# A change to a kernel

A Trainium2 kernel in raw Bass for eight cores. Each change is traced through the code before it is run; then its result is given, and at the end why.

## The inputs

The reference program's inputs, by name, type and shape, before any split over the cores:

~~~text
L0_attn_x: float32 [2, 2048, 256]
L0_attn_wq: float32 [256, 256]
L0_attn_bq: float32 [256]
L0_attn_wu: float32 [256, 256]
L0_attn_bu: float32 [256]
L0_ffn_ln_gamma: float32 [256]
L0_ffn_ln_beta: float32 [256]
L0_ffn_fc1_q: int32 [256, 1024]
L0_ffn_fc1_scales: float32 [2, 1024]
L0_ffn_fc1_bias: float32 [1024]
L0_ffn_fc2_q: int32 [1024, 256]
L0_ffn_fc2_scales: float32 [8, 256]
L0_ffn_fc2_bias: float32 [256]
~~~

## The kernel

This version passes the check below. Parts that the changes do not touch are left out, as marked.

~~~python
from contextlib import ExitStack
import numpy as np
import concourse.bass as bass
import concourse.mybir as mybir
F32 = mybir.dt.float32
F32R = mybir.dt.float32r
I32 = mybir.dt.int32
ALU = mybir.AluOpType
ACT = mybir.ActivationFunctionType
AX = mybir.AxisListType
NCORES = 8
P = 128
EMB = 256
HD = 16
CH = EMB // HD
ROWS = 512
GROUPS = ROWS // P
EH = EMB // P
PLACES = CH // EH
F = 1024
FC = F // P
EPS = 1e-5
SCALE = float(EMB) ** -0.5
BOUND_LIMIT = 60.0
EXACT_INTEGER = 4096.0
LARGEST_EXP = 85.0
RSQRT_GUESS = float(0x5F3759DF + 0x40000000 - 0x00400000)
QT = 512
QS = P * CH // QT
VW = 32
K_ROWS = 4 * HD
COPIES = P // K_ROWS
LATER = GROUPS - 1
WARM = (14, 4, 18)
REST_STEPS = (9, 7, 9)
RING = 6
SCORE_SLOTS = 3
CHUNKS = GROUPS * CH
HALVES = 2 * CHUNKS
NEWTON = 3
KEYS0, TURN_Q, TURN_H, TURN_X, TOP, FC1, FC2 = 0, 3, 5, 7, 9, 10, 10 + EH * FC
SIDE = FC2 + EH * FC
PROJECT_FROM = 4
FIRST_SIDE = 1
def pe_order():
    steps = [(range(0, 2), False, range(0), False)]
    for t in range(CHUNKS):
        steps.append((range(min(2 * t + 2, HALVES), min(2 * t + 4, HALVES)), True, range(t, t + 1), False))
    return steps
STEPS = pe_order()
def side_order():
    places, unit, projected = {}, 0, 0
    for i, (halves, before, chunks, behind) in enumerate(STEPS):
        for behind_chunks, wanted, weighed in ((False, before, chunks.start), (True, behind, chunks.stop)):
            g, c = divmod(weighed - 1, CH)
            if not wanted or weighed <= FIRST_SIDE or weighed - 1 >= CHUNKS - 1 or (c < 1 and g) or c > CH - 2:
                continue
            if projected < g and c >= PROJECT_FROM:
                places[i, behind_chunks] = ("project", projected), weighed - 1, halves.stop - 1
                projected += 1
            elif unit < SIDE:
                places[i, behind_chunks] = unit, weighed - 1, halves.stop - 1
                unit += 1
    assert unit == SIDE and projected == GROUPS - 1
    return places
SIDE_PLACES = side_order()
SIDE_AT = {unit: weighed for unit, weighed, _ in SIDE_PLACES.values() if unit in range(SIDE)}
SCORED_AT = {unit: half for unit, _, half in SIDE_PLACES.values()}
ORDER_OF_SIDES = [unit for unit, _, _ in SIDE_PLACES.values()]
SIDES_BEFORE_PROJECT = [ORDER_OF_SIDES.index(("project", g)) - g for g in range(GROUPS - 1)]
HEAD_OF_SIDE = [(SIDE_AT[n] - 1) // CH for n in range(SIDE)]
WEIGHED_BEFORE = {n: chunks.start for halves, _, chunks, _ in STEPS for n in halves}
for n in range(RING, HALVES):
    assert (n - RING) // 2 < WEIGHED_BEFORE[n]
def build_program():
    nc = bass.Bass("TRN2", target_bir_lowering=False, num_devices=NCORES)
    def dram(name, shape, dt=F32, kind="ExternalInput"):
        return nc.dram_tensor(name, shape, dt, kind=kind).ap()
    n_columns = 5 * EH + FC + FC * EH + EH * FC
    x_rows = dram("x_rows", [GROUPS, P, EMB])
    x_cols = dram("x_cols", [EH, P, ROWS])
    wq_t = dram("wq_t", [P, EH, EMB])
    wu_t = dram("wu_t", [P, EH, EMB])
    fc1_q = dram("fc1_q", [P, EH * F], I32)
    fc2_q = dram("fc2_q", [P, FC * EMB], I32)
    columns = dram("columns", [P, n_columns])
    bq_row = dram("bq_row", [1, EMB])
    out_cols = dram("out_cols", [EH, P, ROWS], kind="ExternalOutput")
    with ExitStack() as ctx:
        def sb(name, shape, dt=F32):
            return ctx.enter_context(nc.sbuf_tensor(name, shape, dt))
        def sem(name):
            return ctx.enter_context(nc.semaphore(name))
        with ExitStack() as early:
            w1_again = early.enter_context(nc.sbuf_tensor("w1_again", [P, EH * F], I32))
            w2_again = early.enter_context(nc.sbuf_tensor("w2_again", [P, FC * EMB], I32))
            w_lo = early.enter_context(nc.sbuf_tensor("w_lo", [P, FC * EMB], F32R))
            w1_int = early.enter_context(nc.sbuf_tensor("w1_int", [P, EH * F], I32))
            w2_int = early.enter_context(nc.sbuf_tensor("w2_int", [P, FC * EMB], I32))
            key_rows = early.enter_context(nc.sbuf_tensor("key_rows", [P, CH, 2 * COPIES, 2, HD], F32R))
            query_rows = early.enter_context(nc.sbuf_tensor("query_rows", [P, CH, 2, 2, HD], F32R))
            q0_hi = early.enter_context(nc.sbuf_tensor("q0_hi", [P, CH, HD], F32R))
            q0_lo = early.enter_context(nc.sbuf_tensor("q0_lo", [P, CH, HD], F32R))
        ring = sb("ring", [P, RING, 2 * QT])
        y_hi = sb("y_hi", [P, FC, ROWS], F32R)
        y_lo = sb("y_lo", [P, FC, ROWS], F32R)
        keys = sb("keys", [P, GROUPS, CH, P], F32R)
        queries = sb("queries", [P, GROUPS, PLACES, P], F32R)
        values = sb("values", [P, GROUPS, CH, VW])
        x_in = sb("x_in", [P, GROUPS, EMB])
        xT = sb("xT", [P, EH, ROWS])
        xn = sb("xn", [P, GROUPS, EMB])
        hn = sb("hn", [P, GROUPS, EMB])
        x_half = sb("x_half", [P, EH, ROWS])
        hT = sb("hT", [P, EH, ROWS])
        hT_hi = sb("hT_hi", [P, EH, ROWS], F32R)
        hT_lo = sb("hT_lo", [P, EH, ROWS], F32R)
        wq_sb = sb("wq_sb", [P, EH, EMB])
        wu_sb = sb("wu_sb", [P, EH, EMB])
        w1_hi = sb("w1_hi", [P, EH * F], F32R)
        w2_hi = sb("w2_hi", [P, FC * EMB], F32R)
        cols = sb("cols", [P, n_columns])
        bq_sb = sb("bq_sb", [1, EMB])
        q_hi = sb("q_hi", [P, LATER, EH, P], F32R)
        q_lo = sb("q_lo", [P, LATER, EH, P], F32R)
        q_rows = sb("q_rows", [P, GROUPS, EMB])
        columns_bc = sb("columns_bc", [P, 2, EMB])
        own_diag = sb("own_diag", [P, LATER, P])
        q_sq = sb("q_sq", [P, GROUPS, EMB])
        y_pre = sb("y_pre", [P, 3, ROWS])
        u = sb("u", [P, EH, ROWS])
        b2_half = sb("b2_half", [P, EH])
        s2_quarter = sb("s2_quarter", [P, EH, FC])
        ident = sb("ident", [P, P])
        ones = sb("ones", [P, P])
        minus_ones = sb("minus_ones", [P, P])
        ones_r = sb("ones_r", [2, P], F32R)
        warm_exp = sb("warm_exp", [P, 1])
        stats = sb("stats", [P, GROUPS, 6])
        ln_mv = sb("ln_mv", [P, GROUPS, 2])
        ln_half = sb("ln_half", [P, 2 * GROUPS])
        ln_rstd = sb("ln_rstd", [P, 2 * GROUPS])
        ln_tmp = sb("ln_tmp", [P, 2 * GROUPS])
        length2 = sb("length2", [P, GROUPS, CH])
        own_top = sb("own_top", [P, GROUPS])
        head_top = sb("head_top", [P, GROUPS])
        shift = sb("shift", [P, GROUPS])
        w_top = sb("w_top", [P, 2])
        excess = sb("excess", [P, 3])
        excess_top = sb("excess_top", [P, 1])
        excess_all = sb("excess_all", [1, 1])
        wide = sb("wide", [1, 1], I32)
        rden = sb("rden", [P, QT // VW])
        res = sb("res", [P, 2, EH, P])
        acc_T = sb("acc_T", [P, QT])
        attn = sb("attn", [P, EH, P])
        attn_T = sb("attn_T", [P, EH, P])
        y_tanh = [x_in[:, 2 * b:2 * b + 2, :].rearrange("p g e -> p (g e)") for b in range(2)]
        y = [xn[:, 2 * b:2 * b + 2, :].rearrange("p g e -> p (g e)") for b in range(2)]
        s_cols = hT[:, :, :].rearrange("p h n -> p (h n)").rearrange("p (g h n) -> p g h n", h=EH, n=P)
        half_max = q_hi[:, 0, 0, :].bitcast(F32).rearrange("p (t h) -> p t h", h=2)
        row_max = q_hi[:, 0, 1, 0:CHUNKS].bitcast(F32)
        neg = q_hi[0:CHUNKS, 1, 0, :].bitcast(F32)
        neg_hi = q_lo[0:CHUNKS, 0, 0, :]
        neg_lo = q_lo[0:CHUNKS, 0, 1, :]
        gate = hn[:, :, :].rearrange("p g e -> p (g e)").rearrange("p (h n) -> p h n", h=EH)
        gate_den = q_sq[:, :, :].rearrange("p g e -> p (g e)").rearrange("p (h n) -> p h n", h=EH)
        at = 0
        def column(n):
            nonlocal at
            at += n
            return cols[:, at - n:at]
        bq_c, bu_c, gamma_c, beta_c, b2_c = (column(EH) for _ in range(5))
        b1_c = column(FC)
        s1_c = column(FC * EH).rearrange("p (f k) -> p f k", k=EH)
        s2_c = column(EH * FC)
        scores_ps = ctx.enter_context(nc.psum_tensor("scores", [P, SCORE_SLOTS * 2 * QT], F32))
        accs_ps = ctx.enter_context(nc.psum_tensor("accs", [P, 2 * QT], F32))
        score_ps = [scores_ps[:, i * 2 * QT:(i + 1) * 2 * QT] for i in range(SCORE_SLOTS)]
        acc_ps = [accs_ps[:, 0:QT], accs_ps[:, QT:2 * QT]]
        bank = [scores_ps[:, i * QT:(i + 1) * QT] for i in range(2 * SCORE_SLOTS)]
        x_loaded = [sem(f"x_loaded{g}") for g in range(GROUPS)]
        wq_loaded = sem("wq_loaded")
        cols_loaded = sem("cols_loaded")
        w_loaded = [sem("w1_loaded"), sem("w2_loaded")]
        late_loaded = sem("late_loaded")
        bq_loaded = sem("bq_loaded")
        ident_ready = sem("ident_ready")
        ones_ready = sem("ones_ready")
        ones_r_ready = sem("ones_r_ready")
        value_ones_ready = sem("value_ones_ready")
        x0_cols_loaded = sem("x0_cols_loaded")
        x_cols_loaded = sem("x_cols_loaded")
        minus_ones_ready = sem("minus_ones_ready")
        bc_in_psum = sem("bc_in_psum")
        bc_saved = sem("bc_saved")
        raw_in_psum = sem("raw_in_psum")
        centred = sem("centred")
        ln_step = [sem("ln_first_step"), sem("ln_rest_step")]
        xn_ready = sem("xn_ready")
        hn_ready = sem("hn_ready")
        q_rows_ready = sem("q_rows_ready")
        q0_hi_ready = sem("q0_hi_ready")
        q0_lo_ready = sem("q0_lo_ready")
        key_hi_spread = [sem("key_hi_first_spread"), sem("key_hi_rest_spread")]
        key_lo_spread = [sem("key_lo_first_spread"), sem("key_lo_rest_spread")]
        query_hi_spread = sem("query_hi_spread")
        query_lo_spread = sem("query_lo_spread")
        query_bank_turned = sem("query_bank_turned")
        key_bank_turned = sem("key_bank_turned")
        queries0_ready = [sem("queries0_first_ready"), sem("queries0_rest_ready")]
        keys0_ready = sem("keys0_ready")
        q_hi_ready = sem("q_hi_ready")
        q_lo_ready = sem("q_lo_ready")
        stacked = [None] + [sem(f"stacked{g}") for g in range(1, GROUPS)]
        q_sq_ready = sem("q_sq_ready")
        values_ready = sem("values_ready")
        length2_ready = sem("length2_ready")
        own_top_ready = sem("own_top_ready")
        own_diag_ready = sem("own_diag_ready")
        tops_in_psum = sem("tops_in_psum")
        head_top_ready = sem("head_top_ready")
        shift_ready = sem("shift_ready")
        neg_ready = sem("neg_ready")
        neg_whole_ready = sem("neg_whole_ready")
        shift_stacked = sem("shift_stacked")
        hT_hi_ready = sem("hT_hi_ready")
        hT_lo_ready = sem("hT_lo_ready")
        w_hi_ready = sem("w_hi_ready")
        w_lo_ready = sem("w_lo_ready")
        side_in_psum = sem("side_in_psum")
        side_free = sem("side_free")
        y_tanh_ready = sem("y_tanh_ready")
        y_ready = sem("y_ready")
        y_hi_ready = sem("y_hi_ready")
        y_lo_ready = sem("y_lo_ready")
        halves_ready = sem("halves_ready")
        clamped_ready = sem("clamped_ready")
        exp_u_ready = sem("exp_u_ready")
        gate_den_ready = sem("gate_den_ready")
        gate_rec_ready = sem("gate_rec_ready")
        gate_ready = sem("gate_ready")
        excess_ready = sem("excess_ready")
        check_in_psum = sem("check_in_psum")
        wide_ready = sem("wide_ready")
        scored = sem("scored")
        exped = sem("exped")
        pv_done = sem("pv_done")
# ... lines 249 to 263 left out
        def rows_of(g):
            return slice(g * P, (g + 1) * P)
        def side_count(again, n):
            return SIDE + n - FC1 + 1 if again else n + 1
        def group_count(again, g):
            return again * GROUPS + g
        def shift_rows(g):
            return (y_hi if g < 2 else y_lo)[0:2, (g % 2) * FC // 2:(g % 2 + 1) * FC // 2, :]\
                .rearrange("r f n -> r (f n)").rearrange("r (c b n) -> r b c n", b=COPIES, n=P)
        STACKS = 2 * COPIES * 4
        def s_place(g, h):
            return acc_ps[g % 2][:, h * P:(h + 1) * P] if g < GROUPS - 1 else bank[h][:, 0:P]
# ... lines 276 to 280 left out
        FIRST_KEYS, REST_KEYS = slice(0, 4), slice(4, CH)
        def spread_keys(part, which):
            return key_rows[:, which, :, part, :]
        def row_part(part, which):
            n = which.stop - which.start
            return (q0_hi, q0_lo)[part][:, which, :].bitcast(F32).unsqueeze(2).to_broadcast([P, n, 2 * COPIES, HD])
        @block.sync
        def _(sp):
# ... lines 289 to 295 left out
            def stack(g, part, key_place, query_place):
                flat = part[:, g - 1, :, :].bitcast(F32)
                for copy in range(COPIES):
                    for place in key_place:
                        start = copy * K_ROWS + place * HD
                        sp.dma_start(keys[start:start + HD, g, :, :].bitcast(F32)
                                     .rearrange("d (c h) n -> d c (h n)", h=EH),
                                     flat.rearrange("p h n -> p (h n)")).then_inc(stacked[g], 16)
                    for place in query_place:
                        start = copy * K_ROWS + place * HD
                        sp.dma_start(queries[start:start + HD, g, :, :].bitcast(F32), flat[:, copy, :])\
                            .then_inc(stacked[g], 16)
# ... lines 308 to 312 left out
            def store(again):
                for g in range(GROUPS):
                    if g < GROUPS - 1:
                        sp.wait_ge(res_ready, again * (GROUPS - 1) + g + 1)
                    else:
                        sp.wait_ge(last_res_ready, EH * (again + 1))
                    sp.dma_start(out_cols[:, :, rows_of(g)].rearrange("h p n -> p h n"), res[:, g % 2, :, :])\
                        .then_inc(stored[g % 2], 16)
            def stack_shift(row, tile):
                for half, shifts in enumerate((y_hi, y_lo)):
                    sp.dma_start(shifts[row:row + 1, :, :].bitcast(F32).rearrange("p f n -> p (f n)"),
                                 tile[half * CHUNKS // 2:(half + 1) * CHUNKS // 2, :].bitcast(F32)).then_inc(shift_stacked, 16)
            store(0)
            sp.wait_ge(wide_ready, 1)
# ... lines 327 to 339 left out
        def _(pool):
# ... lines 341 to 349 left out
            def square(g):
                pool.wait_ge(values_ready, g + 1)
                pool.tensor_tensor(q_sq[:, g, :].rearrange("p (c d) -> p c d", d=HD), values[:, g, :, 0:HD],
                                   values[:, g, :, 0:HD], ALU.mult).then_inc(q_sq_ready, 1)
            def round_weights(n):
                pool.wait_ge(w_loaded[n], 16)
                pool.tensor_scalar((w1_hi, w2_hi)[n][:, :], (w1_int, w2_int)[n][:, :], -128.0, 1.0,
                                   ALU.add, ALU.mult).then_inc(w_hi_ready, 1)
# ... lines 358 to 369 left out
            def normalise_rows(dst, first, done):
                for g in range(GROUPS):
                    pool.tensor_scalar(dst[:, g, :], x_in[:, g, :], ln_mv[:, g, 0:1], ln_rstd[:, first + g:first + g + 1],
                                       ALU.subtract, ALU.mult).then_inc(done, 1)
# ... lines 374 to 376 left out
            for h in range(EH):
                pool.wait_ge(side_free, side_count(0, TURN_H + h))
                pool.tensor_scalar(hT_hi[:, h, :], hT[:, h, :], 1.0, 0.0, ALU.mult, ALU.add).then_inc(hT_hi_ready, 1)
                pool.wait_ge(hT_hi_ready, h + 1)
# ... lines 381 to 399 left out
            def finish(again):
                for g in range(GROUPS - 1):
                    n = group_count(again, g)
                    pool.wait_ge(s_saved, EH * (n + 1))
                    if again * 2 + g >= 2:
                        pool.wait_ge(stored[g % 2], 16 * (again * 2 + g // 2))
                    pool.tensor_tensor(res[:, g % 2, :, :], s_cols[:, g, :, :], gate[:, :, rows_of(g)], ALU.mult)\
                        .then_inc(gated, 1)
                    pool.wait_ge(gated, again * (GROUPS - 1) + g + 1)
                    pool.tensor_tensor(res[:, g % 2, :, :], res[:, g % 2, :, :], xT[:, :, rows_of(g)], ALU.add)\
                        .then_inc(res_ready, 1)
# ... lines 411 to 422 left out
        def _(act):
# ... lines 424 to 441 left out
            def tanh(again, f):
                n = again * FC + f
                act.wait_ge(side_free, side_count(again, FC1 + EH * f + EH - 1))
                if n >= 2:
                    act.wait_ge(y_ready, n - 1)
                act.activation(y_tanh[f % 2], y_pre[:, f % 3, :], ACT.Tanh, scale=0.5).then_inc(y_tanh_ready, 1)
            def exp_u(again, h):
                act.wait_ge(clamped_ready, again * EH + h + 1)
                act.activation(gate_den[:, h, :], gate_den[:, h, :], ACT.Exp, scale=-1.0).then_inc(exp_u_ready, 1)
            def exponential(again, n):
                g = n // (2 * CH)
                if not again and n % (2 * CH) == 0:
                    act.wait_ge(shift_ready, min(g, 1) + 1)
                act.wait_ge(scored, again * HALVES + n + 1)
                act.activation(ring[:, n % RING, :], score_ps[n % SCORE_SLOTS], ACT.Exp,
                               bias=0.0 if again else shift[:, g:g + 1], scale=SCALE).then_inc(exped, 1)
            for n in range(HALVES):
                exponential(0, n)
                for f in range(FC):
# ... lines 461 to 467 left out
            with act.If(is_wide):
                for f in range(FC):
                    tanh(1, f)
                for h in range(EH):
                    exp_u(1, h)
                for n in range(HALVES):
                    exponential(1, n)
        @block.vector
        def _(dve):
# ... lines 477 to 508 left out
            def centre(g):
                dve.wait_ge(bc_saved, 1)
                dve.wait_ge(raw_in_psum, g + 1)
                dve.scalar_tensor_tensor(out=q_rows[:, g, :], in0=minus_w_sum, scalar=ln_mv[:, g, 0:1], in1=raw_ps[g],
                                         op0=ALU.mult, op1=ALU.add).then_inc(centred, 1)
            def scaled(out, g, layout):
                return dve.scalar_tensor_tensor(out=out, in0=q_rows[:, g, :].rearrange(layout, h=EH, d=HD),
                                                scalar=ln_rstd[:, g:g + 1], in1=bq_bc.rearrange(layout, h=EH, d=HD),
                                                op0=ALU.mult, op1=ALU.add)
# ... lines 518 to 559 left out
            def lengths(g):
                dve.wait_ge(q_sq_ready, g + 1)
                dve.tensor_reduce(length2[:, g, :], q_sq[:, g, :].rearrange("p (c d) -> p c d", d=HD), AX.X, ALU.add)\
                    .then_inc(length2_ready, 1)
            def own_tops(first, last):
                dve.wait_ge(length2_ready, last)
                dve.tensor_reduce(own_top[:, first:last], length2[:, first:last, :], AX.X, ALU.max).then_inc(own_top_ready, 1)
                dve.wait_ge(own_top_ready, min(first, 1) + 1)
                for g in range(first, last):
                    dve.tensor_scalar(own_diag[:, max(g - 1, 0), :], ident[:, :], own_top[:, g:g + 1], None, ALU.mult)\
                        .then_inc(own_diag_ready, 1)
            def head_shifts(first, last, source):
                dve.tensor_reduce(head_top[:, first:last], source.rearrange("p (g n) -> p g n", n=P), AX.X, ALU.max)\
                    .then_inc(head_top_ready, 1)
                dve.wait_ge(head_top_ready, min(first, 1) + 1)
                dve.tensor_scalar(shift[:, first:last], head_top[:, first:last], -SCALE, None, ALU.mult)\
                    .then_inc(shift_ready, 1)
# ... lines 577 to 596 left out
            def bank_of(again, n):
                return acc_ps[1 if again else (HEAD_OF_SIDE[n] + 1) % 2]
            def save_keys0(i):
                dve.wait_ge(side_in_psum, KEYS0 + i)
                dve.tensor_copy(keys[:, 0, i * 4:(i + 1) * 4, :].rearrange("p c n -> p (c n)"), key_bank[i])\
                    .then_inc(keys0_ready, 1)
                dve.wait_ge(keys0_ready, i + 1)
                dve.sem_inc(side_free, 1)
            def split_q(i):
                n, first, last = TURN_Q + i, (0, 2)[i], (2, 3)[i]
                part = bank_of(0, n)[:, 0:(last - first) * EMB].rearrange("p (g h n) -> p g h n", h=EH, n=P)
                dve.wait_ge(side_in_psum, n + 1)
                dve.tensor_copy(q_hi[:, first:last, :, :], part).then_inc(q_hi_ready, 1)
                dve.wait_ge(q_hi_ready, i + 1)
                dve.tensor_tensor(q_lo[:, first:last, :, :], part, q_hi[:, first:last, :, :].bitcast(F32), ALU.subtract)\
                    .then_inc(q_lo_ready, 1)
                dve.wait_ge(q_lo_ready, i + 1)
                dve.sem_inc(side_free, 1)
            def halve_scales():
                dve.wait_ge(cols_loaded, 16)
                dve.tensor_scalar(b2_half[:, :], b2_c, 0.5, None, ALU.mult).then_inc(halves_ready, 1)
                dve.tensor_scalar(s2_quarter[:, :, :].rearrange("p h f -> p (h f)"), s2_c, 0.25, None, ALU.mult)\
                    .then_inc(halves_ready, 1)
            def turn_x(h):
                n = TURN_X + h
                dve.wait_ge(halves_ready, 2)
                dve.wait_ge(side_in_psum, n + 1)
                dve.tensor_scalar(x_half[:, h, :], bank_of(0, n), b2_half[:, h:h + 1], None, ALU.add).then_inc(side_free, 1)
            def turn_h(h):
                n = TURN_H + h
                dve.wait_ge(side_in_psum, n + 1)
                dve.tensor_scalar(hT[:, h, :], bank_of(0, n), gamma_c[:, h:h + 1], beta_c[:, h:h + 1],
                                  ALU.mult, ALU.add).then_inc(side_free, 1)
            def fc1_sum(again, f, k):
                n, m = FC1 + EH * f + k, again * FC + f
                dve.wait_ge(side_in_psum, side_count(again, n))
                pre = y_pre[:, f % 3, :]
                if k == 0:
                    if m >= 3:
                        dve.wait_ge(y_ready, m - 2)
                    dve.tensor_scalar(pre, bank_of(again, n), s1_c[:, f, 0:1], b1_c[:, f:f + 1], ALU.mult, ALU.add)\
                        .then_inc(side_free, 1)
                else:
                    dve.wait_ge(side_free, side_count(again, n - 1))
                    dve.scalar_tensor_tensor(out=pre, in0=bank_of(again, n), scalar=s1_c[:, f, 1:2], in1=pre,
                                             op0=ALU.mult, op1=ALU.add).then_inc(side_free, 1)
            def hidden(again, f):
                m = again * FC + f
                dve.wait_ge(y_tanh_ready, m + 1)
                if m >= 2:
                    dve.wait_ge(y_lo_ready, m - 1)
                dve.scalar_tensor_tensor(out=y[f % 2], in0=y_tanh[f % 2], scalar=1.0, in1=y_pre[:, f % 3, :],
                                         op0=ALU.add, op1=ALU.mult).then_inc(y_ready, 1)
            def add_z(again, h, f):
                n = FC2 + FC * h + f
                dve.wait_ge(side_in_psum, side_count(again, n))
                if f == 0:
                    dve.wait_ge(side_free, TURN_X + h + 1)
                else:
                    dve.wait_ge(side_free, side_count(again, n - 1))
                dve.scalar_tensor_tensor(out=u[:, h, :], in0=bank_of(again, n), scalar=s2_quarter[:, h, f:f + 1],
                                         in1=(u if f else x_half)[:, h, :], op0=ALU.mult, op1=ALU.add).then_inc(side_free, 1)
            def clamp_u(again, h):
                dve.wait_ge(side_free, side_count(again, FC2 + FC * (h + 1) - 1))
                dve.tensor_scalar(gate_den[:, h, :], u[:, h, :], LARGEST_EXP, -LARGEST_EXP, ALU.min, ALU.max)\
                    .then_inc(clamped_ready, 1)
            def gate_reciprocal(again, h, g):
                dve.wait_ge(gate_den_ready, again * EH + h + 1)
                dve.reciprocal(gate[:, h, rows_of(g)], gate_den[:, h, rows_of(g)]).then_inc(gate_rec_ready, 1)
# ... lines 666 to 715 left out
            def excesses(part):
                if part < 2:
                    dve.wait_ge(w_hi_ready, part + 1)
                    dve.tensor_reduce(w_top[:, part:part + 1], (w1_hi, w2_hi)[part][:, :].bitcast(F32), AX.X, ALU.max,
                                      apply_absolute_value=True).then_inc(excess_ready, 1)
                    return
                dve.wait_ge(length2_ready, GROUPS)
# ... lines 723 to 729 left out
            def side(n):
# ... lines 731 to 738 left out
                elif n == TOP:
                    dve.wait_ge(side_in_psum, n + 1)
                    head_shifts(1, GROUPS, bank_of(0, n)[:, 0:LATER * P])
                    dve.wait_ge(shift_ready, 2)
                    dve.sem_inc(side_free, 1)
                elif n < FC2:
                    fc1_sum(0, *divmod(n - FC1, EH))
                else:
                    add_z(0, *divmod(n - FC2, FC))
                if FC1 + EH + 1 <= n < FC1 + EH * (FC + 1) + 1 and (n - FC1 - 1) % EH == 0:
                    hidden(0, (n - FC1 - 1) // EH - 1)
                if n + 1 < len(REST_STEPS):
                    for _ in range(REST_STEPS[n + 1]):
                        next(rest)
                if n == len(REST_STEPS) - 1:
                    for _ in rest:
                        pass
# ... lines 756 to 762 left out
                if n >= FC2 and (n - FC2 + 1) % FC == 0:
                    clamp_u(0, (n - FC2) // FC)
            def side_at(i, behind):
                if (i, behind) in SIDE_PLACES:
                    what = SIDE_PLACES[i, behind][0]
                    if what in range(SIDE):
                        side(what)
                    else:
                        save_s(0, what[1])
            for i, (_, _, chunks, _) in enumerate(STEPS):
                side_at(i, False)
                for t in chunks:
                    g, c = divmod(t, CH)
                    if c == CH - 1 and g < GROUPS - 1:
                        normalise(0, g)
                        if g < 2:
                            excesses(g)
                    for q in range(GROUPS):
                        if t == SIDE_AT[FC2 + FC] + 2 + q:
                            gate_reciprocal(0, 0, q)
                        if t == SIDE_AT[SIDE - 1] + 2:
                            gate_reciprocal(0, 1, q)
                side_at(i, True)
            normalise(0, GROUPS - 1)
            dve.wait_ge(check_in_psum, 1)
            dve.tensor_reduce(excess_all[:, :], acc_ps[0][0:1, 0:P], AX.X, ALU.max).then_inc(excess_ready, 1)
            dve.wait_ge(excess_ready, 7)
            dve.tensor_scalar(wide[:, :], excess_all[:, :], 1.0, None, ALU.is_gt).then_inc(wide_ready, 1)
            save_s(0, GROUPS - 1)
            dve.wait_ge(wide_ready, 1)
            is_wide = dve.value_load(wide[0:1, 0:1])
            with dve.If(is_wide):
                def rest_of_weights(n):
                    dve.wait_ge(w_loaded[n], 32)
                    dve.scalar_tensor_tensor(out=w_lo[:, :], in0=(w1_again, w2_again)[n][:, :], scalar=-128.0,
                                             in1=(w1_hi, w2_hi)[n][:, :].bitcast(F32), op0=ALU.add, op1=ALU.subtract)\
                        .then_inc(w_lo_ready, 1)
                rest_of_weights(0)
                for f in range(FC):
                    for k in range(EH):
                        fc1_sum(1, f, k)
                    hidden(1, f)
                rest_of_weights(1)
                for h in range(EH):
                    for f in range(FC):
                        add_z(1, h, f)
                    clamp_u(1, h)
                for h in range(EH):
                    for g in range(GROUPS):
                        gate_reciprocal(1, h, g)
                for t in range(CHUNKS):
                    for h in range(2):
                        dve.wait_ge(rowmax_scored, 2 * t + h + 1)
                        dve.tensor_reduce(half_max[:, t, h:h + 1], score_ps[h][:, :], AX.X, ALU.max)\
                            .then_inc(rowmax_reduced, 1)
                dve.wait_ge(rowmax_reduced, 2 * CHUNKS)
                dve.tensor_reduce(row_max[:, :], half_max[:, :, :], AX.X, ALU.max).then_inc(row_max_ready, 1)
                dve.wait_ge(row_max_turned, 1)
                dve.tensor_scalar(neg_hi[:, :], score_ps[2][0:CHUNKS, 0:P], -1.0, None, ALU.mult).then_inc(neg_ready, 1)
                dve.tensor_scalar(neg[:, :], score_ps[2][0:CHUNKS, 0:P], -1.0, None, ALU.mult).then_inc(row_max_turned, 1)
                dve.wait_ge(row_max_turned, 2)
                dve.wait_ge(neg_ready, 1)
                dve.tensor_tensor(neg_lo[:, :], neg[:, :], neg_hi[:, :].bitcast(F32), ALU.subtract).then_inc(neg_ready, 1)
                for g in range(GROUPS):
                    normalise(1, g)
                    save_s(1, g)
        @block.tensor
        def _(pe):
            def turn_q(g, place):
                for h in range(EH):
                    mm = pe.transpose(place[:, h * P:(h + 1) * P], q_rows[:, g, h * P:(h + 1) * P], ident[:, :])
                return mm
            def keep_warm(place, times):
                for _ in range(times):
                    pe.transpose(place[:, 0:P], ident[:, :], ident[:, :])
            def turn_queries0(i):
                for c in range(4 * i, 4 * i + 4):
                    mm = pe.transpose(query_bank[i][:, (c % 4) * P:(c % 4 + 1) * P], query_rows[:, 2 * c:2 * c + 2, :, :, :]
                                      .bitcast(F32).rearrange("p c l r d -> p (c l r d)"), ident[:, :])
                mm.then_inc(query_bank_turned, 1)
            def turn_keys0(i):
                for t in range(4 * i, 4 * i + 4):
                    mm = pe.transpose(key_bank[i][:, (t % 4) * P:(t % 4 + 1) * P], key_rows[:, t, :, :, :].bitcast(F32)
                                      .rearrange("p r l d -> p (r l d)"), ident[:, :])
                return mm
            def head_tops(first, last, place):
                mm = pe.matmul(place, ones[:, :], own_diag[:, 0:last - first, :].rearrange("p g n -> p (g n)"),
                               start=True, stop=True)
                return mm
            pe.wait_ge(ident_ready, 2)
            keep_warm(accs_ps, WARM[0])
            pe.wait_ge(minus_ones_ready, 1)
            pe.wait_ge(wq_loaded, 16)
            for k in range(EH):
                pe.matmul(bc_ps[:, 0:EMB], minus_ones[:, :], wq_sb[:, k, :], start=(k == 0), stop=(k == EH - 1))
            pe.wait_ge(ones_ready, 1)
            pe.wait_ge(bq_loaded, 16)
            pe.matmul(bc_ps[:, EMB:2 * EMB], ones[0:1, :], bq_sb[:, :], start=True, stop=True).then_inc(bc_in_psum, 1)
            def raw(g):
                for k in range(EH):
                    mm = pe.matmul(raw_ps[g], xT[:, k, rows_of(g)], wq_sb[:, k, :], start=(k == 0), stop=(k == EH - 1))
                mm.then_inc(raw_in_psum, 1)
            pe.wait_ge(x0_cols_loaded, 16)
            raw(0)
            pe.wait_ge(x_cols_loaded, 16)
            for g in range(1, GROUPS):
                raw(g)
            keep_warm(bank[4], WARM[1])
            pe.wait_ge(key_hi_spread[0], 1)
            pe.wait_ge(key_lo_spread[0], 1)
            turn_keys0(0).then_inc(key_bank_turned, 1)
            pe.wait_ge(query_lo_spread, 1)
            pe.wait_ge(query_hi_spread, 1)
            turn_queries0(0)
            turn_queries0(1)
            pe.wait_ge(own_diag_ready, 1)
            head_tops(0, 1, top0_ps).then_inc(tops_in_psum, 1)
            def side(again, n):
                place = acc_ps[1 if again else (HEAD_OF_SIDE[n] + 1) % 2]
                done = side_count(again, n)
                if not again and HEAD_OF_SIDE[n]:
                    g = HEAD_OF_SIDE[n]
                    if HEAD_OF_SIDE[n - 1] < g:
                        pe.wait_ge(acc_turned, EH * g)
                    if n == SIDES_BEFORE_PROJECT[g - 1]:
                        pe.wait_ge(s_saved, EH * g)
                def side_is_free():
                    if n:
                        pe.wait_ge(side_free, done - 1)
                if again:
                    w1, w2 = [w_lo, w_lo, w1_hi, w1_hi], [w_lo, w_lo, w2_hi, w2_hi]
                    parts = [1, 0, 1, 0]
                else:
                    w1, w2, parts = [w1_hi] * 2, [w2_hi] * 2, [1, 0]
                if n < TURN_Q:
                    if n == KEYS0:
                        pe.wait_ge(key_hi_spread[1], 1)
                        pe.wait_ge(key_lo_spread[1], 1)
                        pe.wait_ge(centred, GROUPS)
                    side_is_free()
                    mm = turn_keys0(n - KEYS0 + 1)
                elif n < TURN_H:
                    groups = ((1, 2), (3,))[n - TURN_Q]
                    pe.wait_ge(q_rows_ready, groups[-1])
                    side_is_free()
                    for i, g in enumerate(groups):
                        mm = turn_q(g, place[:, i * EMB:(i + 1) * EMB])
                elif n < TOP:
                    rows, ready, h = (hn, hn_ready, n - TURN_H) if n < TURN_X else (xn, xn_ready, n - TURN_X)
                    pe.wait_ge(ready, GROUPS)
                    side_is_free()
                    for g in range(GROUPS):
                        mm = pe.transpose(place[:, g * P:(g + 1) * P], rows[:, g, h * P:(h + 1) * P], ident[:, :])
                elif n == TOP:
                    pe.wait_ge(own_diag_ready, GROUPS)
                    side_is_free()
                    mm = head_tops(1, GROUPS, place[:, 0:LATER * P])
                elif n < FC2:
                    f, k = divmod(n - FC1, EH)
                    if n == FC1:
                        pe.wait_ge(hT_hi_ready, EH)
                        pe.wait_ge(hT_lo_ready, EH)
                        pe.wait_ge(w_hi_ready, 1)
                    side_is_free()
                    for i, (w, lo) in enumerate(zip(w1, parts)):
                        mm = pe.matmul(place, w[:, k * F + f * P:k * F + (f + 1) * P], (hT_hi, hT_lo)[lo][:, k, :],
                                       start=(i == 0), stop=(i == len(parts) - 1))
                else:
                    h, f = divmod(n - FC2, FC)
                    if n == FC2:
                        pe.wait_ge(w_hi_ready, 2)
                    pe.wait_ge(y_hi_ready, again * FC + f + 1)
                    pe.wait_ge(y_lo_ready, again * FC + f + 1)
                    side_is_free()
                    for i, (w, lo) in enumerate(zip(w2, parts)):
                        mm = pe.matmul(place, w[:, f * EMB + h * P:f * EMB + (h + 1) * P], (y_hi, y_lo)[lo][:, f, :],
                                       start=(i == 0), stop=(i == len(parts) - 1))
                mm.then_inc(side_in_psum, 1)
            def score(target, t, h, shifted):
                g, c = divmod(t, CH)
                for b in range(COPIES):
                    half = slice(b * K_ROWS, (b + 1) * K_ROWS)
                    mm = pe.matmul(target[:, b * QT:(b + 1) * QT], keys[half, g, c, :],
                                   queries[half, g, 4 * h:4 * h + 4, :].rearrange("p c n -> p (c n)"),
                                   start=True, stop=not shifted)
                if shifted:
                    for b in range(COPIES):
                        mm = pe.matmul(target[:, b * QT:(b + 1) * QT], ones_r[:, :], shift_rows(g)[:, b, 4 * h:4 * h + 4, :],
                                       start=False, stop=True)
                return mm
            def score_half(again, n):
                t, h = divmod(n, 2)
                g, c = divmod(t, CH)
                if not again and g == 0:
                    if c % 4 == 0 and h == 0:
                        pe.wait_ge(keys0_ready, c // 4 + 1)
                    if t == 0:
                        pe.wait_ge(queries0_ready[h], 1)
                    if n == 1:
                        pe.wait_ge(head_top_ready, 1)
                elif not again and c == 0 and h == 0:
                    pe.wait_ge(stacked[g], 16 * STACKS)
                if n >= SCORE_SLOTS:
                    pe.wait_ge(exped, again * HALVES + n - SCORE_SLOTS + 1)
                score(score_ps[n % SCORE_SLOTS], t, h, again).then_inc(scored, 1)
            def weigh(again, t):
                g, c = divmod(t, CH)
                if c == 0:
                    if not again:
                        pe.wait_ge(values_ready, g + 1)
                        if g == 0:
                            pe.wait_ge(value_ones_ready, 1)
                            pe.wait_ge(centred, GROUPS)
                        pe.wait_ge(side_free, len([n for n in SIDE_AT if SIDE_AT[n] <= t]))
                    n = group_count(again, g)
                    if n >= 2:
                        pe.wait_ge(s_saved, EH * (n - 1))
                pe.wait_ge(exped, again * HALVES + 2 * t + 2)
                for q in range(QS):
                    mm = pe.matmul(acc_ps[g % 2][q * VW:(q + 1) * VW, :], values[:, g, c, :],
                                   ring[:, (2 * t + q // 2) % RING, q % 2 * QT:(q % 2 + 1) * QT], start=(c == 0), stop=(c == CH - 1),
                                   skip_group_check=True)
                if c == CH - 1:
                    mm.then_inc(pv_done, 1)
            def project(again, g):
                pe.wait_ge(late_loaded, 16)
                n = group_count(again, g)
                if g < GROUPS - 1:
                    if not again:
                        pe.wait_ge(side_free, SIDES_BEFORE_PROJECT[g])
                    pe.wait_ge(attn_T_ready, EH * (n + 1))
                    for h in range(EH):
                        for k in range(EH):
                            mm = pe.matmul(s_place(g, h), wu_sb[:, k, h * P:(h + 1) * P], attn_T[:, k, :],
                                           start=(k == 0), stop=(k == EH - 1))
                    mm.then_inc(s_in_psum, EH)
                else:
                    for k in range(EH):
                        pe.wait_ge(attn_T_ready, EH * n + k + 1)
                        for h in range(EH):
                            mm = pe.matmul(s_place(g, h), wu_sb[:, k, h * P:(h + 1) * P], attn_T[:, k, :],
                                           start=(k == 0), stop=(k == EH - 1))
                            if k == EH - 1:
                                mm.then_inc(s_in_psum, 1)
            def side_at(again, i, behind):
                if (i, behind) in SIDE_PLACES:
                    what = SIDE_PLACES[i, behind][0]
                    if what not in range(SIDE):
                        project(again, what[1])
                    elif not again:
                        side(again, what)
            def attention(again):
                for i, (halves, _, chunks, _) in enumerate(STEPS):
                    for n in halves:
                        score_half(again, n)
                    side_at(again, i, False)
                    for t in chunks:
                        weigh(again, t)
                    side_at(again, i, True)
                if not again:
                    pe.wait_ge(side_free, SIDE)
                    pe.wait_ge(s_saved, EH * (GROUPS - 1))
                    pe.wait_ge(excess_ready, 6)
                    pe.transpose(acc_ps[0][0:1, 0:P], excess_top[:, :], ident[:, :]).then_inc(check_in_psum, 1)
                keep_warm(score_ps[2], WARM[2])
                project(again, GROUPS - 1)
            attention(0)
            pe.wait_ge(wide_ready, 1)
            is_wide = pe.value_load(wide[0:1, 0:1])
            with pe.If(is_wide):
                pe.wait_ge(s_saved, EH * GROUPS)
                pe.wait_ge(w_lo_ready, 1)
                for n in range(FC1, FC2):
                    side(1, n)
                pe.wait_ge(w_lo_ready, 2)
                for n in range(FC2, SIDE):
                    side(1, n)
                for t in range(CHUNKS):
                    for h in range(2):
                        if t:
                            pe.wait_ge(rowmax_reduced, 2 * t + h - 1)
                        score(score_ps[h], t, h, False).then_inc(rowmax_scored, 1)
                pe.wait_ge(row_max_ready, 1)
                pe.transpose(score_ps[2][0:CHUNKS, 0:P], row_max[:, :], ident[:, :]).then_inc(row_max_turned, 1)
                pe.wait_ge(ones_r_ready, 1)
                pe.wait_ge(shift_stacked, 16 * 4)
                pe.wait_ge(side_free, side_count(1, SIDE - 1))
                attention(1)
    return nc
def kernel(L0_attn_x, L0_attn_wq, L0_attn_bq, L0_attn_wu, L0_attn_bu, L0_ffn_ln_gamma, L0_ffn_ln_beta,
           L0_ffn_fc1_q, L0_ffn_fc1_scales, L0_ffn_fc1_bias, L0_ffn_fc2_q, L0_ffn_fc2_scales, L0_ffn_fc2_bias):
    from concourse.bass_utils import run_bass_kernel_spmd
    def halves(a):
        return np.asarray(a).reshape(-1, P).T
    def by_place(a):
        a = np.asarray(a)
        return a.reshape(a.shape[:-1] + (EH, PLACES, HD)).swapaxes(-1, -2).reshape(a.shape)
    shape = L0_attn_x.shape
    x = np.asarray(L0_attn_x).reshape(NCORES, ROWS, EMB)
    wq_t = by_place(np.asarray(L0_attn_wq).T).reshape(EH, P, EMB).transpose(1, 0, 2)
    wu_t = np.asarray(L0_attn_wu).T.reshape(EH, 2, EH, 2, HD, EMB).transpose(1, 0, 3, 4, 2, 5).reshape(P, EH, EMB)
    fc1_q = np.asarray(L0_ffn_fc1_q).reshape(EH, P, F).transpose(1, 0, 2).reshape(P, EH * F)
    fc2_q = np.asarray(L0_ffn_fc2_q).reshape(FC, P, EMB).transpose(1, 0, 2).reshape(P, FC * EMB)
    s1 = np.asarray(L0_ffn_fc1_scales).reshape(EH, FC, P).transpose(2, 1, 0).reshape(P, FC * EH)
    s2 = np.asarray(L0_ffn_fc2_scales).reshape(FC, EH, P).transpose(2, 1, 0).reshape(P, EH * FC)
    columns = np.concatenate([halves(by_place(L0_attn_bq)), halves(L0_attn_bu), halves(L0_ffn_ln_gamma),
                              halves(L0_ffn_ln_beta), halves(L0_ffn_fc2_bias), halves(L0_ffn_fc1_bias), s1, s2], axis=1)
    shared = {"wq_t": wq_t, "wu_t": wu_t, "fc1_q": fc1_q, "fc2_q": fc2_q, "columns": columns,
              "bq_row": by_place(L0_attn_bq).reshape(1, EMB)}
    shared = {name: np.ascontiguousarray(a) for name, a in shared.items()}
    in_maps = []
    for core in range(NCORES):
        in_maps.append({"x_rows": np.ascontiguousarray(x[core].reshape(GROUPS, P, EMB)),
                        "x_cols": np.ascontiguousarray(x[core].T.reshape(EH, P, ROWS)), **shared})
    nc = build_program()
    done = run_bass_kernel_spmd(nc, in_maps, core_ids=list(range(NCORES)))
    rows = [done.results[core]["out_cols"].reshape(EMB, ROWS).T for core in range(NCORES)]
    return np.ascontiguousarray(np.concatenate(rows, axis=0).reshape(shape))
~~~

## The check

Each version is built for the chip and then run in the instruction-level simulator with its race detector on. The run must end, and the outputs must be finite and agree with the reference within bounds. A version can fail by a data race, a semaphore race, a deadlock, NaN or inf, wrong values, a read of memory that it has not written, or a refusal by the build. The simulator fills memory that was never written with NaN and refuses most reads of bytes that still belong to an earlier tile. The race detector takes semaphore waits and drains, with what follows from them, as order. Queue order serves between TensorE's matmuls and transposes, except in the row-tile case below; on another engine it does not order a compute instruction's write after an earlier compute instruction's read, whatever the distance. It also counts as data races, when nothing orders them, two engines on one PSUM bank and 32-partition quadrant, reads included; two matmuls from different row tiles of one tiling mode into one bank and quadrant; and two Pool instructions in which different Q7 cores both read or both write the same 16 partitions, the cores being counted from each operand's start partition. A wait on an engine's compute instruction covers its earlier compute instructions. Most reads of SBUF or PSUM bytes last written under another tensor's name are refused, padding included.

## Change 1, to the kernel above

~~~diff
--- before.py
+++ after.py
@@ -42,10 +42,14 @@
 SIDE = FC2 + EH * FC
 PROJECT_FROM = 4
 FIRST_SIDE = 1
+FULL_PERIODS = range(2, 11)
 def pe_order():
-    steps = [(range(0, 2), False, range(0), False)]
-    for t in range(CHUNKS):
-        steps.append((range(min(2 * t + 2, HALVES), min(2 * t + 4, HALVES)), True, range(t, t + 1), False))
+    steps, half, t = [(range(0, SCORE_SLOTS), False, range(0), False)], SCORE_SLOTS, 0
+    for period in range(-(-CHUNKS // 3)):
+        full = period in FULL_PERIODS
+        for halves, before, chunks, behind in ((2, full, 1, True), (3, full, 2, False), (1, False, 0, not full)):
+            steps.append((range(half, min(half + halves, HALVES)), before, range(t, min(t + chunks, CHUNKS)), behind))
+            half, t = steps[-1][0].stop, steps[-1][2].stop
     return steps
 STEPS = pe_order()
 def side_order():
~~~

### Trace

1. The single hunk adds `FULL_PERIODS = range(2, 11)` and rewrites `pe_order()`. Each period of three chunks now becomes three steps that score 2, 3 and 1 halves and weigh 1, 2 and 0 chunks, with side units before or behind the weighs. Through `STEPS` this moves `SIDE_PLACES`, `SIDE_AT`, `HEAD_OF_SIDE`, `SIDES_BEFORE_PROJECT` and `WEIGHED_BEFORE`. It therefore shifts accesses to `ring`, `score_ps`, `acc_ps` and `keys`, and waits on `keys0_ready`, `side_free`, `side_in_psum` and `s_saved`. No buffer or shape changes.

2. Do the steps cover everything? The opening step is halves 0..2. Period p begins at half 6p+3 and chunk 3p. Period 0 gives halves 3,4 with chunk 0; halves 5,6,7 with chunks 1,2; half 8 with none. Period 20 reaches half 127 in its second step, and its third is empty. Period 21 has only chunk 63. All 128 halves and 64 chunks appear once.

3. Does the ring assertion hold? Half 6p+4 needs chunk 3p-1 weighed, and start is 3p. Half 6p+7 needs chunk 3p, and start is 3p+1. Half 6p+8 needs chunk 3p+1, and start is 3p+3. `assert (n - RING) // 2 < WEIGHED_BEFORE[n]` passes. Each weigh 3p+2 needs halves through 6p+5, and 6p+7 is already scored.

4. Does `assert unit == SIDE and projected == GROUPS - 1` hold? SIDE is 10+16+16 = 42. Period 0's first step has behind=True with weighed 1, dropped by `weighed <= FIRST_SIDE`. Its third step has weighed 3, so unit 0 goes there. Period 1 gives units 1,2; periods 2 to 4 give 3..11; period 5 gives 12, its weighed-16 places being dropped by `c > CH - 2`. Periods 6 to 10 give 13..26 and project 0; 11 to 15 give 27..34 and project 1; 16 to 20 give 35..41 and project 2. That is 42 units and three projects, so the module loads.

5. Are the accumulator banks still guarded? `weigh` at t=16 waits for `side_free` 13 (units 0..12), at t=32 for 27, at t=48 for 35. Those units are all issued earlier on the tensor queue. `SIDES_BEFORE_PROJECT` is [16, 29, 37], and units 16, 29 and 37 have heads 1, 2 and 3, so `if n == SIDES_BEFORE_PROJECT[g - 1]` meets each. Unit 13 is the first of head 1 and waits for `acc_turned`. These close.

6. Are the first head's keys ready when scored? `score_half` has `if c % 4 == 0 and h == 0: pe.wait_ge(keys0_ready, c // 4 + 1)`. Half 8 is t=4, c=4, h=0, so it waits for 2. `save_keys0(i)` increments `keys0_ready` once, after `dve.wait_ge(side_in_psum, KEYS0 + i)`. For i=1 it needs `side_in_psum` 1, which the tensor engine raises at the end of unit 0, `mm = turn_keys0(n - KEYS0 + 1)` with argument 1.

7. Where is unit 0 on the tensor queue? In `attention` the order is `score_half` for the halves, `side_at(..., False)`, the weighs, `side_at(..., True)`. Period 0's third step has halves range(8, 9) and unit 0 behind. Half 8 is thus issued before unit 0. In the old order unit 0 sat in the step with halves 6,7, before half 8, so the wait was satisfiable.

8. Could another increment raise `keys0_ready` to 2? The only printed increment is in `save_keys0`, whose own `dve.wait_ge(keys0_ready, i + 1)` fits one increment per call. The body of the vector `side` is partly left out, but bank 1's keys cannot exist before `turn_keys0(1)`, and `turn_keys0(0)` is the only turn outside the side units. The Trainium skill's overview says that each engine has its own instruction stream and that engines synchronize only through semaphores, so nothing carries the tensor queue past this wait. The vector engine sits in `save_keys0(1)`, the scalar engine at `scored` 9, and the tensor engine at half 8.

9. Does something fail earlier? Halves 0..7 use c=0..3, covered by `keys0_ready` 1. Half 4 now precedes weigh 0 but waits for `exped` 2 before reusing slot 1. Halves 0..3 keep their old order. No earlier fault appears.

10. The cycle in steps 6 to 8 holds on every schedule: half 8 waits on keys that only a later tensor instruction turns. Left-out lines might use `SCORED_AT` in a build assertion, but nothing printed shows one. The forecast is a deadlock during the first head.

Verdict before the run: it deadlocks (chance of passing: 3 in 100).

### Result

The version deadlocked.

~~~text
DeadlockException: Deadlock detected!
simulate(): machine quiescent with 5 timeline(s) still parked — deadlock:
  Core 0: PE waits for DVE, DVE waits for PE.
  The program has branches, so an instruction said to be still to come may never run.
  Core 0: PE is stuck at I-1925 (EventSemaphore, just before kernel.py:949): keys0_ready (Sem138) is 1 and must be >= 2. DVE I-986 (TensorCopy, kernel.py:605) would add 1, but comes 1 instruction after I-985, where DVE is stuck; 2 more instructions would add to it.
  Core 0: DVE is stuck at I-985 (EventSemaphore, just before kernel.py:605): side_in_psum (Sem159) is 0 and must be >= 1. PE I-1935 (Matmult, kernel.py:849) would add 1, but comes 10 instructions after I-1925, where PE is stuck; 73 more instructions would add to it.
  Core 0: SP is stuck at I-54 (EventSemaphore, just before kernel.py:305): q_hi_ready (Sem139) is 0 and must be >= 1. DVE I-1032 (TensorCopy, kernel.py:613) would add 1, but comes 47 instructions after I-985, where DVE is stuck; 1 more instruction would add to it.
  Core 0: ACT is stuck at I-352 (EventSemaphore, just before kernel.py:460): scored (Sem174) is 8 and must be >= 9. PE I-1928 (Matmult, kernel.py:949) would add 1, but comes 3 instructions after I-1925, where PE is stuck; 247 more instructions would add to it.
  Core 0: PL is stuck at I-159 (EventSemaphore, just before kernel.py:371): q_rows_ready (Sem125) is 0 and must be >= 1. DVE I-1019 (TensorScalarPtr, kernel.py:561) would add 1, but comes 34 instructions after I-985, where DVE is stuck; 2 more instructions would add to it.
~~~

## Trying a fix

Steps 6 to 8 found it: PE at 1925 needs `keys0_ready` 2, DVE at 985 needs `side_in_psum` 1 from PE's later 1935. The culprit is `(1, False, 0, not full)`; its side unit must follow weigh 3p+2 but precede half 6p+8.

~~~diff
--- before.py
+++ after.py
@@ -48,5 +48,5 @@
     for period in range(-(-CHUNKS // 3)):
         full = period in FULL_PERIODS
-        for halves, before, chunks, behind in ((2, full, 1, True), (3, full, 2, False), (1, False, 0, not full)):
+        for halves, before, chunks, behind in ((2, full, 1, True), (3, full, 2, not full), (1, False, 0, False)):
             steps.append((range(half, min(half + halves, HALVES)), before, range(t, min(t + chunks, CHUNKS)), behind))
             half, t = steps[-1][0].stop, steps[-1][2].stop
~~~

Unit 0 now follows weigh 2 and precedes half 8; units 1 and 2 precede halves 16 and 24. Unit numbering, `SIDE_AT`, `HEAD_OF_SIDE` and the vector order stay the same, so both assertions still hold. Only `SCORED_AT` falls by one for moved units, all outside the FC1 range except early ones. Left-out lines that read it, and a later fault hidden by the first deadlock, remain the risks, but a pass is likely. Chance of passing: 82 in 100.

The patched version passed the check.

The run confirms that the cycle is gone; it was not run on a chip. The patch cures it, but ten periods give up scoring half 6p+8 ahead of a side place. "must follow weigh 3p+2 but precede half 6p+8" overstates: only period 0 needs the second part, and the first keeps the change's placement. "except early ones" is false: no moved unit is in the FC1 range, 10 to 25. Uses of `SCORED_AT` were guessed.

## Why change 1 failed

A wait can be met only if its producer is not queued, even through another engine, behind the waiting instruction on the same in-order stream. The rule comes from the code, and the Trainium skill's overview states that engines synchronize only through semaphores. Before the change, unit 0 shared the step of halves 6 and 7, ahead of half 8. A chip (not run) would hang too, as the skill's hang page describes unsatisfiable waits.

The trace in hindsight. Steps 6 and 7 decided it. Recounted: 42 units and three projects; `side_free` waits of 13, 27 and 35; `SIDES_BEFORE_PROJECT` of 16, 29 and 37. The patched version keeps these counts, since the moved places keep their weighed values. Step 8 leaned on the partly omitted vector `side` for the call of `save_keys0(1)`, and step 10 left open a build assertion on `SCORED_AT`. The first result settles both: DVE is parked at that wait, and the kernel did build.

To carry over. When a change regroups one engine's issue order, place each producer unit against the first instruction on that same queue whose wait depends on it through another engine, and recompute which slots the filters such as `weighed <= FIRST_SIDE` discard.
